# Reordered GpSimd schedule of the fast path: split mean correction, finer and earlier record gathers, and looser pacing of the gather queue

A Trainium2 kernel in raw Bass, reviewed for correctness before it was run.

## The reference

~~~python
import numpy as np
import jax
import jax.numpy as jnp
def _softmax(x, axis=-1):
    return jax.nn.softmax(x, axis=axis)
def _gelu(x):
    return jax.nn.gelu(x, approximate=True)
def _silu(x):
    return jax.nn.silu(x)
def _sigmoid(x):
    return jax.nn.sigmoid(x)
def _layernorm(x, axis=-1, eps=1e-05):
    m = jnp.mean(x, axis=axis, keepdims=True)
    v = jnp.var(x, axis=axis, keepdims=True)
    return (x - m) / jnp.sqrt(v + eps)
def _scatter_add(tgt, idx, src, axis=0):
    return tgt.at[idx].add(src)
def _segment_sum(src, seg, n):
    return jax.ops.segment_sum(src, seg, n)
kernel_name = 'mk_adj_preln_d2_adj_r2_2c888b'
def setup_inputs(seed: int=0):
    np.random.seed(seed)
    _w = jnp.asarray
    def _rec_inputs():
        import jax
        import jax.numpy as jnp
        _gk = jax.random.key(seed)
        x = -0.001003 + 1 * jax.random.normal(jax.random.fold_in(_gk, 1), (6144, 128), jnp.float32)
        _a = jax.random.bernoulli(jax.random.fold_in(_gk, 2), 0.000325521, (6144, 6144))
        adj = _a.astype(jnp.int32)
        return (x, adj)
    x, adj = _rec_inputs()
    def _L0_gnn_setup():
        import jax, jax.numpy as jnp
        import numpy as np
        M = 6144
        N = 6144
        D = 128
        TEMPERATURE = 0.07
        NEG_PAD = jnp.float32(-2 ** 32 + 1)
        key = jax.random.key(seed)
        k1, k2, k3, k4 = jax.random.split(key, 4)
        xx_anchor = jax.random.normal(k1, (M, D), dtype=jnp.float32)
        inp = jax.random.normal(k2, (N, D), dtype=jnp.float32)
        adj = (jax.random.uniform(k3, (M, N)) < 0.002).astype(jnp.int32)
        limit = jnp.sqrt(6.0 / (D + D)).astype(jnp.float32)
        weight = jax.random.uniform(k4, (D, D), minval=-limit, maxval=limit, dtype=jnp.float32)
        return {'xx_anchor': xx_anchor, 'input': inp, 'adj': adj, 'weight': weight}
    _L0_gnn_all = _L0_gnn_setup()
    _L0_gnn_in = {k: v for k, v in _L0_gnn_all.items() if k in ('input', 'weight')}
    del _L0_gnn_all
    def _L1_gnn_setup():
        import jax, jax.numpy as jnp
        import numpy as np
        N = 4096
        IN = 128
        OUT = 128
        THR = 0.0001
        ALPHA = 0.2
        NEG = -1000000000.0
        key = jax.random.key(seed)
        k1, k2, k3, k4 = jax.random.split(key, 4)
        inp = jax.random.normal(k1, (N, IN), jnp.float32)
        W = jax.random.normal(k2, (IN, OUT), jnp.float32) * (1.414 * np.sqrt(2.0 / (IN + OUT)))
        a = jax.random.normal(k3, (2 * OUT, 1), jnp.float32) * (1.414 * np.sqrt(2.0 / (2 * OUT + 1)))
        adj = jax.random.randint(k4, (N, N), 0, 2, jnp.int32)
        return {'input': inp, 'W': W, 'a': a, 'adj': adj, 'M': N}
    _L1_gnn_all = _L1_gnn_setup()
    _L1_gnn_in = {k: v for k, v in _L1_gnn_all.items() if k in ('W', 'a')}
    del _L1_gnn_all
    return {'x': x, 'adj': adj, 'L0_gnn_input': _L0_gnn_in['input'], 'L0_gnn_weight': _L0_gnn_in['weight'], 'L1_gnn_W': _L1_gnn_in['W'], 'L1_gnn_a': _L1_gnn_in['a']}
def reference(x, adj, L0_gnn_input, L0_gnn_weight, L1_gnn_W, L1_gnn_a):
    import jax
    import jax.numpy as jnp
    def _L0_gnn_ref(xx_anchor, input, adj, weight):
        import jax, jax.numpy as jnp
        import numpy as np
        M = 6144
        N = 6144
        D = 128
        TEMPERATURE = 0.07
        NEG_PAD = jnp.float32(-2 ** 32 + 1)
        anchor_adj = jnp.einsum('md,de,ne->mn', xx_anchor, weight, input)
        scores = jnp.where(adj > 0, anchor_adj, NEG_PAD)
        atten = jax.nn.softmax(scores / TEMPERATURE, axis=1)
        return atten @ input
    def _L1_gnn_ref(input, W, a, adj, M):
        import jax, jax.numpy as jnp
        import numpy as np
        N = 4096
        IN = 128
        OUT = 128
        THR = 0.0001
        ALPHA = 0.2
        NEG = -1000000000.0
        h = input @ W
        a_src = a[:OUT, 0]
        a_dst = a[OUT:, 0]
        e = jax.nn.leaky_relu((h[:M] @ a_src)[:, None] + (h @ a_dst)[None, :], negative_slope=ALPHA)
        valid = (adj[:M] > 0) & (h.sum(axis=1) != 0)[None, :]
        att = jax.nn.softmax(jnp.where(valid, e, NEG), axis=1)
        att = jnp.where(valid, att, 0.0)
        L = valid.sum(axis=1).astype(h.dtype)
        top = att.max(axis=1)
        attention = jnp.where(att >= THR, att, 0.0) * L[:, None]
        attention = jnp.where((top > THR)[:, None], attention, 0.0)
        h_prime = attention @ h
        return jax.nn.elu(h[:M] + h_prime)
    h = jnp.maximum(_layernorm(x, axis=-1), 0.0)
    x = x + _L0_gnn_ref(h, L0_gnn_input, adj, L0_gnn_weight)
    h = jnp.maximum(_layernorm(x, axis=-1), 0.0)
    x = x + _L1_gnn_ref(h, L1_gnn_W, L1_gnn_a, adj, 6144)
    return x
_drawn_inputs = setup_inputs
def setup_inputs(seed=0):
    import zlib
    import numpy as np
    out = dict(_drawn_inputs(seed))
    spreads = {}
    factors = {}
    for name, (base, spread) in spreads.items():
        noise = np.random.default_rng([zlib.crc32(name.encode()), seed]).standard_normal(out[name].shape)
        drawn = base * np.exp(spread * noise) if base else spread * noise
        out[name] = jnp.asarray(drawn.astype(out[name].dtype))
    for name, factor in factors.items():
        out[name] = (out[name] * factor).astype(out[name].dtype)
    return out
~~~

## The kernel before

This version passed the check below.

Parts that the change does not touch are left out, as marked.

~~~python
import concourse.bass as bass
from concourse import mybir
import itertools
from contextlib import ExitStack
F32 = mybir.dt.float32
BF16 = mybir.dt.bfloat16
I32 = mybir.dt.int32
U32 = mybir.dt.uint32
U8 = mybir.dt.uint8
F8 = mybir.dt.float8e4
ALU = mybir.AluOpType
ACT = mybir.ActivationFunctionType
AX = mybir.AxisListType.X
P = 128
EPS = 1e-5
TEMPERATURE = 0.07
NEG_PAD = float(-2 ** 32 + 1)
NEG = -1000000000.0
THR = 0.0001
ALPHA = 0.2
RSQRT_SEED = float(0x5F3759DF)
LIMIT = 0
# ... lines 23 to 44 left out
def dense_path(nc, x, adj, inp, w0, w1, a, out):
    N, D = x.shape
    T = N // P
    C = 512
    NC = N // C
    Q = C // P
# ... lines 51 to 54 left out
    with ExitStack() as ctx:
        def sb(name, shape, dt=F32):
            return ctx.enter_context(nc.sbuf_tensor("d_" + name, shape, dt))
        def sem(name):
            return ctx.enter_context(nc.semaphore("d_" + name))
        x_all = sb("x_all", [P, T, D])
        key_in = sb("key_in", [P, D])
        values = sb("values", [P, T, D])
# ... lines 63 to 94 left out
        def pb(name):
            return ctx.enter_context(nc.psum_tensor("d_" + name, [P, C], F32))
# ... lines 97 to 103 left out
        with nc.Block() as block:
            @block.sync
            def _(sp):
                sp.dma_start(x_all[:], x_v).then_inc(loaded, 16)
                sp.dma_start(values[:], inp_v).then_inc(loaded, 16)
                sp.dma_start(w_sb[:, 0, :], w0).then_inc(loaded, 16)
# ... lines 110 to 159 left out
        def attention(layer):
# ... lines 161 to 170 left out
            with nc.Block() as block:
# ... lines 172 to 187 left out
                def _(dve):
                    link = Chain(dve, chain)
                    with dve.Fori(0, T) as t:
                        xt = x_all[:, t, :]
                        if layer == 0:
                            layer_norm_relu(link, xt).then_inc(hid_r, 1)
# ... lines 194 to 238 left out
                        else:
                            link(nc.vector.scalar_tensor_tensor(z[:], out_ps[:, 0:D], factor[:], values[:, t, :],
                                                                ALU.mult, ALU.add))
                            nc.vector.tensor_scalar(zneg[:], z[:], 0.0, None, ALU.min).then_inc(z_r, 1)
                            link(nc.vector.tensor_scalar(z[:], z[:], 0.0, -1.0, ALU.max, ALU.add))
                            dve.wait_ge(e_r, t + 1)
# ... lines 245 to 311 left out
        with nc.Block() as block:
            @block.vector
            def _(dve):
                link = Chain(dve, chain)
                with dve.Fori(0, T) as t:
                    layer_norm_relu(link, x_all[:, t, :]).then_inc(hid_r, 1)
                    dve.wait_ge(parts_r, t + 1)
                    link(nc.vector.tensor_scalar(col_valid[:, bass.ds(t * P, P)], out_ps[:, 0:P], 0.0, None,
# ... lines 320 to 330 left out
                    nc.tensor.matmul(tp_ps[1][:, 0:P], hid_t[:], w_sb[:, 1, :], start=True, stop=True)
                    nc.tensor.matmul(tp_ps[1][:, P:2 * P], w_sb[:, 1, :], hid_t[:], start=True,
                                     stop=True).then_inc(both_r, 1)
                    pe.wait_ge(both_kept, 2 * t + 2)
                    pe.wait_ge(valid_kept, t + 1)
                    nc.tensor.matmul(sm_ps[:, 0:P], a_dst_b[:], proj_t[:], start=True, stop=True)
                    nc.tensor.matmul(out_ps[:, 0:P], ones[:], proj_t[:], start=True, stop=True)
                    nc.tensor.matmul(sm_ps[:, 2 * P:2 * P + 1], proj_t[:], a_sb[:, 0:1], start=True,
                                     stop=True).then_inc(parts_r, 1)
            @block.scalar
            def _(act):
                with act.Fori(0, T) as t:
                    act.wait_ge(hid_turned, t + 1)
                    nc.scalar.copy(hid_t[:], tp_ps[0][:, 0:P]).then_inc(hid_kept, 1)
                    act.wait_ge(both_r, t + 1)
                    nc.scalar.copy(values[:, t, :], tp_ps[1][:, 0:P]).then_inc(both_kept, 1)
                    nc.scalar.copy(proj_t[:], tp_ps[1][:, P:2 * P]).then_inc(both_kept, 1)
                    act.wait_ge(parts_r, t + 1)
                    nc.scalar.copy(keys_t[:, bass.ds(t * P, P)], sm_ps[:, 0:P]).then_inc(parts_kept, 1)
                    nc.scalar.copy(src_all[:, bass.ds(t, 1)], sm_ps[:, 2 * P:2 * P + 1]).then_inc(parts_kept, 1)
                    act.wait_ge(parts_kept, 2 * t + 2)
        attention(1)
        stored = sem("stored")
        with nc.Block() as block:
            @block.sync
            def _(sp):
                sp.dma_start(out_v, x_all[:]).then_inc(stored, 16)
                sp.wait_ge(stored, 16)
def fast_path(nc, x, adj, inp, w0, w1, a, out, overflow):
    N, D = x.shape
    T = N // P
    B = 4
    SIZES = [B] * (T // B)
    PART = 16
    NB = len(SIZES)
    FROM = [sum(SIZES[:b]) for b in range(NB)]
    FOLD = 512
    BLOCKS = N // FOLD
    G = 3
    THIRD = N // G
    TB = THIRD // FOLD
    RING = 4
    QUARTERS = 4
    NKEY = QUARTERS * 8
    LEVELS = 3
    SLOTS = 16
    BG = B * G
    LW = 2 * SLOTS + 1
    LP = LW + 1
    FEW = 4
    REC = D + 3
    BIAS_E = 127
    FAR = 1e30
    KEY_BITS = 9
    SMALL = 448
    PIECES = 3
    RW = PIECES * SLOTS
    GAP = 512.0
    Q = 8
    NQ = T // Q
    QG = Q * G
    PK = 3 * PIECES + 1
    inp_v = inp.rearrange("(p t) d -> p t d", p=P)
    a_v = a.rearrange("(k d) o -> d (k o)", k=2)
    tables = [nc.dram_tensor(f"table{g}", [THIRD, REC], F32, kind="Internal").ap() for g in range(G)]
    def rows_of(tensor, b, start=0):
        t0, size = FROM[b] - start, SIZES[b]
        return tensor[t0 * P:(t0 + size) * P, :].rearrange("(p j) d -> p j d", j=size)
    def table_of(b):
        g = FROM[b] * P // THIRD
        return rows_of(tables[g], b, g * THIRD // P)
    def last_of(g):
        return max(b for b in range(NB) if FROM[b] * P < (g + 1) * THIRD)
    ctx = ExitStack()
    with ctx:
        def sb(name, shape, dt=F32):
            return ctx.enter_context(nc.sbuf_tensor(name, shape, dt))
        def sem(name):
            return ctx.enter_context(nc.semaphore(name))
        def bank(name):
            return ctx.enter_context(nc.psum_tensor(name, [P, 512], F32))
        x_all = sb("x_all", [P, T, D])
        E0 = sb("E0", [P, T, REC])
        arena = sb("arena", [P, 2 * T * REC])
        inp_sb = E0[:].rearrange("p t c -> p (t c)")[:, 0:T * D].rearrange("p (t d) -> p t d", d=D)
        ring = arena[:, 0:RING * THIRD].bitcast(I32).rearrange("p (r c) -> p r c", r=RING)
        sign = arena[:, RING * THIRD:RING * THIRD * 3 // 2].bitcast(BF16).rearrange("p (r c) -> p r c", r=RING)
        E = [E0[:]] + [arena[:, i * T * REC:(i + 1) * T * REC].rearrange("p (t c) -> p t c", c=REC) for i in range(2)]
        X_late = arena[:, T * REC:T * REC + BG * D].rearrange("p (e d) -> p e d", d=D)
        R_all = sb("R_all", [P, T * G, P], F8)
        RT_all = sb("RT_all", [P, T * G, P], F8)
        ohs_all = sb("ohs_all", [P, T * G, SLOTS], BF16)
        idx_all = sb("idx_all", [P, T * G], U32)
        idx_near = sb("idx_near", [P, T, G], U32)
        src_all = sb("src_all", [P, T])
        pen_all = sb("pen_all", [P, T, SLOTS], BF16)
        empty_all = sb("empty_all", [P, T])
        keys = sb("keys", [P, 2, B, QUARTERS, 8], I32)
        cand = sb("cand", [P, B, LEVELS, NKEY])
        lists = sb("lists", [P, B, SLOTS])
        lists3 = sb("lists3", [P, 2, B, G, LP], BF16)
# ... lines 432 to 449 left out
        X = sb("X", [P, 2, BG, D])
        mean_w = sb("mean_w", [P, B, D])
        g_r = sb("g_r", [P, B, D])
        g3 = sb("g3", [P, PIECES, B, D], BF16)
# ... lines 454 to 506 left out
        K = [bank("K0"), bank("K1")]
        SA, SB = bank("SA"), bank("SB")
# ... lines 509 to 520 left out
        ws_kept, mean_kept, inp_summed, empty_r, mean_added, RT_r = (sem(s) for s in (
            "ws_kept", "mean_kept", "inp_summed", "empty_r", "mean_added", "RT_r"))
        signed, folded, keys_used = sem("signed"), sem("folded"), sem("keys_used")
        deg_r, pref_r, R_r, lists_r, lists_kept = sem("deg_r"), sem("pref_r"), sem("R_r"), sem("lists_r"), sem("lists_kept")
        idx_r = sem("idx_r")
# ... lines 526 to 532 left out
        table_stored = [sem("table_stored0"), sem("table_stored1")]
        hx_r, hx_turned, hx_kept, g_made, g_high, g3_r = (sem(s) for s in (
            "hx_r", "hx_turned", "hx_kept", "g_made", "g_high", "g3_r"))
        over_r, over_sum = sem("over_r"), sem("over_sum")
        E_r = [[sem(f"E{g}_r{i}") for i in range(NQ)] for g in range(G)]
        h2_r = [sem("h2_r0"), sem("h2_r1")]
        take_r, rows2_r, cen2, ex2_r, pk_r, shares2_r, d2_r, exp2_e_r, RTp2_r, att2_r, z_r, e_r, out_r, out_stored = (
            sem(s) for s in ("take_r", "rows2_r", "cen2", "ex2_r", "pk_r", "shares2_r", "d2_r", "exp2_e_r", "RTp2_r",
                             "att2_r", "z_r", "e_r", "out_r", "out_stored"))
        def tiles(b):
            return bass.ds(FROM[b], SIZES[b])
        def edges(b):
            return bass.ds(FROM[b] * G, SIZES[b] * G)
        def wait(eng, s, value):
            if value > 0:
# ... lines 548 to 578 left out
        RPARTS = [sum((SIZES[k] * G + 3) // 4 for k in range(b)) for b in range(NB + 1)]
# ... lines 580 to 584 left out
        def halves(j):
            return [b for b in range(NB) if FROM[b] // B == j]
        def rows4(j):
            return bass.ds(j * B, B)
# ... lines 589 to 592 left out
        with nc.Block() as block:
            @block.sync
            def _(sp):
# ... lines 596 to 598 left out
                for n in range(NB):
                    for u in range(SIZES[n]):
                        for third in range(G):
                            load = (FROM[n] + u) * G + third
                            wait(sp, signed, load - RING + 1)
                            sp.dma_start(ring[:, load % RING, :],
                                         rows_of(adj, n)[:, u, third * THIRD:(third + 1) * THIRD]
                                         ).then_inc(adj_loaded[load % RING], 16)
                            if load == RING - 1:
# ... lines 608 to 610 left out
                                full = (NB - 2) * B
                                sp.dma_start(x_all[:, 0:full, :].rearrange("p (b j) d -> p b j d", j=B),
                                             x[0:full * P, :].rearrange("(b p j) d -> p b j d", p=P, j=B)
                                             ).then_inc(x_loaded, 16)
                                for b in (NB - 2, NB - 1):
                                    sp.dma_start(x_all[:, tiles(b), :], rows_of(x, b)).then_inc(x_loaded, 16)
                            if load == 2 * RING - 1:
                                sp.dma_start(inp_sb, inp_v).then_inc(inp_loaded, 16)
# ... lines 619 to 624 left out
                def own(j):
                    for b in halves(j):
                        at = FROM[b] - j * B
                        sp.dma_start(hs[:, j % 2, at:at + SIZES[b], :], table_of(b)).then_inc(h2_r[j % 2], 16)
                own(0)
                own(1)
                for j in range(T // B):
# ... lines 632 to 635 left out
                    for b in halves(j):
                        sp.dma_start(rows_of(out, b), x_all[:, tiles(b), :]).then_inc(out_stored, 16)
                sp.wait_ge(out_stored, 16 * NB)
            @block.gpsimd
            def _(pool):
                link = Chain(pool, pool_chain)
                pool.memset(half_c[:], -0.5)
                pool.memset(bits[:], 0.0)
                pool.memset(key_one[:], 0.0)
                link(pool.memset(key_add[:], 0.0))
                for b in range(BLOCKS):
                    last = pool.affine_select(out=bits[:, b, :], in_=bits[:, b, :], compare_op=ALU.not_equal,
                                       fill=float(FOLD // 2 << b), base=0, pattern=[[-1, P]], channel_multiplier=1)
                link(last)
                link(pool.memset(key_one[0:1, :], 1.0))
                link(pool.memset(key_one[32:33, :], 1.0))
                link(pool.memset(key_add[0:1, :], float(FOLD // 2 << BLOCKS)))
                pool.iota(key_add[32:33, :], pattern=[[1, FOLD]], base=-(FOLD // 2), channel_multiplier=0,
                          allow_small_or_imprecise_dtypes=True).then_inc(key_const, 1)
                pool.wait_ge(key_const, 1)
                pool.memset(ident[:], 0.0)
                pool.memset(tri_lt[:], 1.0)
                pool.memset(tri_le[:], 1.0)
                pool.memset(ones[:], 1.0)
                pool.memset(a_sb[:, 2:3], 1.0)
                pool.memset(cum[:, G, :], 0.0)
                pool.memset(hs[:], 0.0)
                pool.memset(step_of[:], 0.0)
                link(pool.memset(zero_c[:], 0.0))
                pool.affine_select(out=ident[:], in_=ident[:], compare_op=ALU.not_equal, fill=1.0, base=0,
                                   pattern=[[-1, P]], channel_multiplier=1)
                link(pool.affine_select(out=step_of[:], in_=step_of[:], compare_op=ALU.not_equal, fill=1.0, base=0,
                                        pattern=[[-1, P]], channel_multiplier=1))
                pool.affine_select(out=step_of[:], in_=step_of[:], compare_op=ALU.not_equal, fill=-1.0, base=1,
                                   pattern=[[-1, P]], channel_multiplier=1)
                pool.affine_select(out=tri_lt[:], in_=tri_lt[:], compare_op=ALU.is_gt, fill=0.0, base=0,
                                   pattern=[[1, P]], channel_multiplier=-1)
                pool.affine_select(out=tri_le[:], in_=tri_le[:], compare_op=ALU.is_ge, fill=0.0, base=0,
                                   pattern=[[1, P]], channel_multiplier=-1)
                pool.iota(iota_b[:], pattern=[[1, P]], base=0, channel_multiplier=0,
                          allow_small_or_imprecise_dtypes=True)
                pool.iota(slot_of[:], pattern=[[0, BG], [-1, SLOTS]], base=0, channel_multiplier=1,
                          allow_small_or_imprecise_dtypes=True).then_inc(pool_const, 1)
                pool.wait_ge(pool_const, 1)
                link.reset()
                def neighbours(b, first, last):
                    pool.wait_ge(idx_r, b + 1)
                    if b < NB - 1:
                        wait(pool, att_r, b - 1)
                    for e in range(first, last):
                        at = FROM[b] * G + e
                        pool.indirect_dma_start(
                            out=x_of(b)[:, e, :], out_offset=None, in_=inp,
                            in_offset=bass.IndirectOffsetOnAxis(ap=idx_all[:, at:at + 1], axis=0)
                        ).then_inc(X_r[b], 16)
                def mean(b):
                    if b == 0:
                        pool.wait_ge(mean_kept, 1)
                    pool.wait_ge(hx_r, b + 1)
                    pool.wait_ge(empty_r, b + 1)
                    size = SIZES[b]
                    link(pool.tensor_tensor(mean_w[:, 0:size], mean_b[:].unsqueeze(1).broadcast_to([P, size, D]),
                                            empty_all[:, tiles(b)].unsqueeze(2).broadcast_to([P, size, D]), ALU.mult))
                    pool.tensor_tensor(x_all[:, tiles(b), :], x_all[:, tiles(b), :], mean_w[:, 0:size], ALU.add
                                       ).then_inc(mean_added, 1)
                    pool.wait_ge(mean_added, b + 1)
                def records(g, i):
                    for t in range(i * Q, (i + 1) * Q):
                        pool.indirect_dma_start(
                            out=E[g][:, t, :], out_offset=None, in_=tables[g],
                            in_offset=bass.IndirectOffsetOnAxis(ap=idx_near[:, t, g:g + 1], axis=0)
                        ).then_inc(E_r[g][i], 16)
                        if t % FEW == FEW - 1:
                            pool.wait_ge(E_r[g][i], 16 * (t - i * Q + 1))
                def third_stored(g):
                    for q in range(2):
                        pool.wait_ge(table_stored[q], 16 * len(range(q, last_of(g) + 1, 2)))
                EARLY = 8
                HALF = BG // 2
                for n in range(1, NB):
                    neighbours(n - 1, 0, HALF)
                    if n >= 2:
                        mean(n - 2)
                    neighbours(n - 1, HALF, BG)
                    if n == EARLY:
                        pool.wait_ge(inp_summed, 1)
                        third_stored(0)
                    if n >= EARLY:
                        records(0, n - EARLY)
                pool.wait_ge(folded, T * G)
                third_stored(1)
                records(1, 0)
                records(1, 1)
                mean(NB - 2)
                neighbours(NB - 1, 0, HALF)
                mean(NB - 1)
                neighbours(NB - 1, HALF, BG)
                for i in range(2, NQ):
                    records(1, i)
                for i in range(NB - EARLY, NQ):
                    records(0, i)
                third_stored(2)
                for i in range(NQ):
                    records(2, i)
            @block.scalar
            def _(act):
                link = Chain(act, act_chain)
                act.wait_ge(key_const, 1)
                def convert(n, c):
                    load = FROM[n] * G + c
                    act.wait_ge(adj_loaded[load % RING], (load // RING + 1) * 16)
                    wait(act, folded, load - RING + 1)
                    nc.scalar.activation(sign[:, load % RING, :], ring[:, load % RING, :], ACT.Sign, bias=half_c[:],
                                         scale=1.0).then_inc(signed, 1)
                def hidden_x(b):
                    act.wait_ge(ln_x_r, (FROM[b] + SIZES[b] - 1) // PART + 1)
                    wait(act, hx_turned, b)
                    for t in range(SIZES[b]):
                        tile = FROM[b] + t
                        last = nc.scalar.activation(hx[:, t, :], x_all[:, tile, :], ACT.Relu,
                                                    bias=shift_x[:, tile:tile + 1], scale=rstd_x[:, tile:tile + 1])
                    last.then_inc(hx_r, 1)
                def keep_turned_x(b):
                    act.wait_ge(hx_turned, b + 1)
                    wait(act, g_made, b)
                    nc.scalar.copy(hx_t[:, 0:SIZES[b]], cols(W0, b)).then_inc(hx_kept, 1)
                def keep_high(b):
                    act.wait_ge(g_made, b + 1)
                    wait(act, spread_r, FROM[b])
                    nc.scalar.copy(g3[:, 0, 0:SIZES[b]], cols(W0, b)).then_inc(g_high, 1)
                def keep_R(b):
                    for i in range(0, SIZES[b] * G, 4):
                        width = min(4, SIZES[b] * G - i)
                        act.wait_ge(R_made, RPARTS[b] + i // 4 + 1)
                        nc.scalar.copy(R_all[:, bass.ds(FROM[b] * G + i, width), :],
                                       one_hot_bank(i // 4)[:, 0:width * P].rearrange("p (e r) -> p e r", r=P),
                                       saturate=False).then_inc(R_r, 1)
                def keep_RT(b):
                    for i in range(0, SIZES[b] * G, 4):
                        width = min(4, SIZES[b] * G - i)
                        act.wait_ge(RT_made, RPARTS[b] + i // 4 + 1)
                        nc.scalar.copy(RT_all[:, bass.ds(FROM[b] * G + i, width), :],
                                       one_hot_bank(parts_of(b) + i // 4)[:, 0:width * P].rearrange("p (e r) -> p e r", r=P),
                                       saturate=False).then_inc(RT_r, 1)
                def keep_h(b):
                    act.wait_ge(h_r, b + 1)
                    wait(act, table_stored[b % 2], 16 * (b // 2))
                    nc.scalar.copy(hs[:, b % 2, 0:SIZES[b], 0:D], cols(W1, b)).then_inc(h_kept, 1)
                def exponent(b):
                    act.wait_ge(centred, b + 1)
                    nc.scalar.activation(ex[:, 0:SIZES[b]], sc[:, 0:SIZES[b]], ACT.Exp, bias=zero_c[:],
                                         scale=1.0 / TEMPERATURE).then_inc(ex_r, 1)
                def exponent_of_edges(b):
                    act.wait_ge(d_r, b + 1)
                    nc.scalar.activation(x_e[:, 0:SIZES[b] * G], d_e[:, 0:SIZES[b] * G], ACT.Exp, bias=zero_c[:],
                                         scale=1.0 / TEMPERATURE).then_inc(exp_e_r, 1)
                def hidden(b):
                    act.wait_ge(ln_r, b + 1)
                    wait(act, hid_turned, b)
                    for t in range(SIZES[b]):
                        last = nc.scalar.activation(hid[:, t, :], x_all[:, FROM[b] + t, :], ACT.Relu,
                                                    bias=shift[:, t:t + 1], scale=rstd[:, t:t + 1])
                    last.then_inc(hid_r, 1)
# ... lines 799 to 848 left out
                def exponent2_of_edges(i):
                    act.wait_ge(d2_r, i + 1)
                    nc.scalar.activation(x2_e, u_e.rearrange("p t g -> p (t g)"), ACT.Exp, bias=zero_c[:],
                                         scale=1.0).then_inc(exp2_e_r, 1)
                for i in range(NQ + 2):
                    if 0 <= i - 1 < NQ:
                        exponent2_of_edges(i - 1)
                    if 0 <= i - 2:
                        elu_parts(2 * (i - 2))
                    if i < NQ:
                        exponent2(i)
                    if 0 <= i - 2:
                        elu_parts(2 * (i - 2) + 1)
            @block.vector
            def _(dve):
# ... lines 864 to 872 left out
                def find(b, u):
                    tile = FROM[b] + u
                    dve.wait_ge(folded, G * (tile + 1))
                    w = FOLD // QUARTERS
                    for q in range(QUARTERS):
                        last = nc.vector.max(keys[:, b % 2, u, q, :], K[tile % 2][:, q * w:(q + 1) * w])
                    last.then_inc(keys_used, 1)
                def decode(b):
                    q, size = b % 2, SIZES[b]
                    w = size * NKEY
                    dve.wait_ge(keys_used, FROM[b] + size)
                    kk = keys[:, q, 0:size].rearrange("p b q e -> p (b q e)")
                    copy(code_f[:, 0:w], kk)
# ... lines 886 to 914 left out
                def spread_lists(b):
                    q, size = b % 2, SIZES[b]
                    ts(pen_all[:, tiles(b), :], above[:, 0, 0:size], -1.0, FAR, ALU.add, ALU.mult)
                    tt(over_list[:, 0:size], over_list[:, 0:size], lists[:, 0:size, SLOTS - 1], ALU.max)
                    ts(empty_all[:, tiles(b)], cum[:, 0, 0:size], 0.0, None, ALU.is_equal).then_inc(empty_r, 1)
                    per_third = lists[:, 0:size].unsqueeze(2).broadcast_to([P, size, G, SLOTS])
                    link(copy(lists3[:, q, 0:size, :, 0:SLOTS], per_third))
# ... lines 922 to 932 left out
                def columns_of_edges(b):
# ... lines 934 to 944 left out
                    for g in range(G):
                        last = ts(idx_near[:, tiles(b), g], idx_f[:, 0:n_e].rearrange("p (b g) -> p b g", g=G)[:, :, g],
                                  float(g * THIRD + 1), float(-g * THIRD - 1), ALU.max, ALU.add)
                    last.then_inc(idx_r, 1)
                def record(b):
                    q, size = b % 2, SIZES[b]
                    dve.wait_ge(h_r, b + 1)
                    part = small_of(b).rearrange("p (b c) -> p b c", c=3)
                    copy(src_all[:, tiles(b)], part[:, :, 0])
                    link(ts(cap[:, 0:size], part[:, :, 2], 0.0, 2 * FAR, ALU.not_equal, ALU.mult))
                    dve.wait_ge(h_kept, b + 1)
                    dst = hs[:, q, 0:size, D + 2]
                    pieces = hs_b[:, q, 0:size]
                    link(stt(dst, cap[:, 0:size], -FAR, part[:, :, 1], ALU.add, ALU.min))
                    link(copy(pieces[:, :, 2 * D], dst))
                    link(tt(dst_w[:, 0:size], dst, pieces[:, :, 2 * D], ALU.subtract))
                    link(copy(pieces[:, :, 2 * D + 1], dst_w[:, 0:size]))
                    tt(pieces[:, :, 2 * D + 2], dst_w[:, 0:size], pieces[:, :, 2 * D + 1], ALU.subtract).then_inc(rec_r, 1)
                def score(b):
                    n_e = SIZES[b] * G
                    dve.wait_ge(X_r[b], n_e * 16)
                    for t in range(SIZES[b]):
                        dve.wait_ge(spread_r, FROM[b] + t + 1)
                        prod = spread_bank(t)[:, 0:G * P].rearrange("p (g d) -> p g d", g=G)
                        link(tt(prod, prod, x_of(b)[:, t * G:(t + 1) * G, :], ALU.mult))
                        last = nc.vector.reduce_sum(s_e[:, b % 2, t * G:(t + 1) * G], prod, AX)
                        last.then_inc(spread_used, 1)
                def pieces_of_scores(b):
                    n_e = SIZES[b] * G
                    s, parts = s_e[:, b % 2, 0:n_e], s3[:, 0:n_e]
                    dve.wait_ge(spread_used, FROM[b] + SIZES[b])
                    link(copy(parts[:, :, 0], s))
                    link(tt(s_w[:, 0:n_e], s, parts[:, :, 0], ALU.subtract))
# ... lines 978 to 987 left out
                def centre(b):
# ... lines 989 to 991 left out
                    link(nc.vector.reduce_sum(score_, SB[:, 0:size * RW].rearrange("p (b c s) -> p b s c", b=size, c=PIECES), AX))
                    link(tt(score_, score_, pen_all[:, tiles(b), :], ALU.add))
                    link(nc.vector.reduce_max(top, score_, AX))
                    tt(score_, score_, mi[:, 0:size, 0:1].broadcast_to([P, size, SLOTS]), ALU.subtract).then_inc(centred, 1)
# ... lines 996 to 1025 left out
                def norms_of_x(k):
                    part = bass.ds(k * PART, PART)
                    for t in range(PART):
                        last = nc.vector.bn_stats(stats[:, t, :], x_all[:, k * PART + t, :])
                    link(last)
                    for t in range(PART):
# ... lines 1032 to 1037 left out
                def add_attention(b):
                    dve.wait_ge(mean_added, b + 1)
                    dve.wait_ge(att_r, b + 1)
                    link(tt(x_all[:, tiles(b), :], x_all[:, tiles(b), :], cols(att_of(b), b), ALU.add))
                    for t in range(SIZES[b]):
                        last = nc.vector.bn_stats(stats[:, t, :], x_all[:, FROM[b] + t, :])
                    link(last)
                    for t in range(SIZES[b]):
# ... lines 1046 to 1115 left out
                def take(i):
                    for g in range(G):
                        dve.wait_ge(E_r[g][i], Q * 16)
                        pieces = E[g][:, rows8(i), D:D + 2].bitcast(BF16)[:, :, 0:PIECES]
                        last = tt(sel[i % 2][:, :, g], ohs_all[:, edges8(i), :].rearrange("p (t g) s -> p t g s", g=G)[:, :, g, :]
# ... lines 1121 to 1147 left out
                def differences2(i):
# ... lines 1149 to 1156 left out
                    link(tt(u_e, u_e, m[:, :, :, 1], ALU.subtract))
                    ts(u_e, u_e, 0.0, None, ALU.min).then_inc(d2_r, 1)
                def weights2(i):
                    dve.wait_ge(exp2_e_r, i + 1)
# ... lines 1161 to 1172 left out
                def result(j):
                    dve.wait_ge(z_r, j + 1)
                    link(stt(x_all[:, rows4(j), :], z[j % 2], 0.0, x_all[:, rows4(j), :], ALU.max, ALU.add))
                    dve.wait_ge(e_r, j + 1)
                    stt(x_all[:, rows4(j), :], zr[j % 2], -1.0, x_all[:, rows4(j), :], ALU.add, ALU.add).then_inc(out_r, 1)
                for i in range(NQ + 2):
                    e1, e2 = 0 <= i - 1 < NQ, 0 <= i - 2
                    if i < NQ:
                        take(i)
                    if e1:
                        differences2(i - 1)
                    if e2:
                        add_own(2 * (i - 2))
                    if i < NQ:
                        centre2(i)
                    if e1:
                        weights2(i - 1)
                        shares2(2 * (i - 1))
                    if e2:
                        add_own(2 * (i - 2) + 1)
                        result(2 * (i - 2))
                    if i < NQ:
                        norm2(i)
                    if e1:
# ... lines 1197 to 1202 left out
            def _(pe):
                mm, tr = nc.tensor.matmul, nc.tensor.transpose
                pe.wait_ge(key_const, 1)
                def fold(n, c):
                    tile, third = FROM[n] + c // G, c % G
                    load = tile * G + third
                    if third == 0:
# ... lines 1210 to 1214 left out
                    for j in range(TB):
                        last = mm(bank_[:], bits[:, third * TB + j, :], sign[:, load % RING, j * FOLD:(j + 1) * FOLD],
                                  start=False, stop=(third == G - 1 and j == TB - 1))
                    last.then_inc(folded, 1)
                def spread(b, t):
                    pe.wait_ge(g3_r, b + 1)
                    pe.wait_ge(R_r, RPARTS[b + 1])
                    pe.wait_ge(RT_r, RPARTS[b + 1])
                    wait(pe, spread_used, FROM[b] + t // 3)
                    for g in range(G):
                        for c in range(PIECES):
                            last = mm(spread_bank(t)[:, g * P:(g + 1) * P], R_all[:, (FROM[b] + t) * G + g, :],
                                      g3[:, c, t, :], start=(c == 0), stop=(c == PIECES - 1))
                    last.then_inc(spread_r, 1)
# ... lines 1229 to 1236 left out
                def make_R(b):
                    pe.wait_ge(below_r, b + 1)
                    wait(pe, spread_used, FROM[b])
                    for i in range(0, SIZES[b] * G, 4):
                        width = min(4, SIZES[b] * G - i)
                        if i // 4 >= 2:
                            pe.wait_ge(R_r, RPARTS[b] + i // 4 - 1)
                        mm(one_hot_bank(i // 4)[:, 0:width * P], step_of[:],
                           below[:, i:i + width].rearrange("p e r -> p (e r)"), start=True, stop=True).then_inc(R_made, 1)
                def make_RT(b):
                    n = parts_of(b)
                    for k in range(n):
                        width = min(4, SIZES[b] * G - 4 * k)
                        if n + k - 2 < n:
                            pe.wait_ge(R_r, RPARTS[b] + n + k - 1)
# ... lines 1252 to 1257 left out
                def edges_lists(b):
                    pe.wait_ge(R_r, RPARTS[b + 1])
                    pe.wait_ge(lists3_r, b + 1)
                    for t in range(SIZES[b]):
                        for g in range(G):
                            e = t * G + g
                            last = mm(SA[:, e * LW:(e + 1) * LW], R_all[:, FROM[b] * G + e, :],
                                      lists3[:, b % 2, t, g, 0:LW], start=True, stop=True)
                    last.then_inc(lists_r, 1)
                def rows(b):
                    pe.wait_ge(so_r, b + 1)
                    pe.wait_ge(RT_r, RPARTS[b + 1])
                    for t in range(SIZES[b]):
                        for g in range(G):
                            e = t * G + g
                            last = mm(SB[:, t * RW:(t + 1) * RW], RT_all[:, FROM[b] * G + e, :],
                                      pick3[:, e].rearrange("p c s -> p (c s)"), start=(g == 0), stop=(g == G - 1))
                    last.then_inc(rows_r, 1)
                def edge_shares(b):
                    pe.wait_ge(p_r, b + 1)
                    for t in range(SIZES[b]):
                        for g in range(G):
                            e = t * G + g
                            at = B * RW + e * 2 * PIECES
                            last = mm(SB[:, at:at + 2 * PIECES], R_all[:, FROM[b] * G + e, :],
                                      mi3[:, t].rearrange("p c k -> p (c k)"), start=True, stop=True)
                    last.then_inc(pe_r, 1)
# ... lines 1285 to 1294 left out
                def turn_hx(b):
                    pe.wait_ge(hx_r, b + 1)
                    wait(pe, g3_r, b)
                    wait(pe, spread_used, FROM[b])
                    for t in range(SIZES[b]):
                        last = tr(W0[:, t * P:(t + 1) * P], hx[:, t, :], ident[:])
# ... lines 1301 to 1312 left out
                def project_hid(b):
                    pe.wait_ge(hid_kept, b + 1)
                    pe.wait_ge(lists_kept, min(b + 3, NB))
                    wait(pe, rec_r, b)
                    for t in range(SIZES[b]):
# ... lines 1318 to 1389 left out
                def attend2(j):
# ... lines 1391 to 1396 left out
                    last.then_inc(att2_r, 1)
                for i in range(NQ + 2):
                    if 0 <= i - 1 < NQ:
                        edge_shares2(i - 1)
                    if 0 <= i - 2:
                        attend2(2 * (i - 2) + 1)
                    if i < NQ:
                        rows2(i)
                    if 0 <= i - 1 < NQ:
                        attend2(2 * (i - 1))
def build(nc, *args):
    with nc.sbuf_tensor("overflow", [P, 1], I32) as overflow:
# ... lines 1409 to 1413 left out
INPUTS = ["x", "adj", "L0_gnn_input", "L0_gnn_weight", "L1_gnn_W", "L1_gnn_a"]
def kernel(**inputs):
# ... lines 1416 to 1420 left out
    for name in INPUTS:
        array = np.ascontiguousarray(inputs[name])
        arrays["in_" + name] = array
        args.append(nc.dram_tensor("in_" + name, array.shape, mybir.dt.from_np(array.dtype), kind="ExternalInput").ap())
    out = nc.dram_tensor("out_x", arrays["in_x"].shape, F32, kind="ExternalOutput").ap()
# ... lines 1426 to 1429 left out
~~~

## The change

The change keeps the GpSimd queue busy while the adjacency matrix is still being folded. The mean correction is split into a scaling part and an adding part, which are placed between groups of four neighbour gathers. Layer-2 record gathers of the first third are issued in groups of four, paced by `folded`, so that nearly all of them finish before the last batch. A new constant `SPARE` lets one gather stay in flight while the next group is issued, and the tail is reordered so that the last batch's neighbour rows go ahead of the remaining records.

~~~diff
--- before.py
+++ after.py
@@ -377,8 +377,9 @@
     BG = B * G
     LW = 2 * SLOTS + 1
     LP = LW + 1
     FEW = 4
+    SPARE = 1
     REC = D + 3
     BIAS_E = 127
     FAR = 1e30
     KEY_BITS = 9
@@ -687,57 +688,65 @@
                         pool.indirect_dma_start(
                             out=x_of(b)[:, e, :], out_offset=None, in_=inp,
                             in_offset=bass.IndirectOffsetOnAxis(ap=idx_all[:, at:at + 1], axis=0)
                         ).then_inc(X_r[b], 16)
-                def mean(b):
+                def scale_mean(b):
                     if b == 0:
                         pool.wait_ge(mean_kept, 1)
-                    pool.wait_ge(hx_r, b + 1)
                     pool.wait_ge(empty_r, b + 1)
                     size = SIZES[b]
                     link(pool.tensor_tensor(mean_w[:, 0:size], mean_b[:].unsqueeze(1).broadcast_to([P, size, D]),
                                             empty_all[:, tiles(b)].unsqueeze(2).broadcast_to([P, size, D]), ALU.mult))
-                    pool.tensor_tensor(x_all[:, tiles(b), :], x_all[:, tiles(b), :], mean_w[:, 0:size], ALU.add
+                def add_mean(b):
+                    pool.wait_ge(hx_r, b + 1)
+                    pool.tensor_tensor(x_all[:, tiles(b), :], x_all[:, tiles(b), :], mean_w[:, 0:SIZES[b]], ALU.add
                                        ).then_inc(mean_added, 1)
                     pool.wait_ge(mean_added, b + 1)
-                def records(g, i):
-                    for t in range(i * Q, (i + 1) * Q):
+                def records(g, first, last):
+                    for t in range(first, last):
                         pool.indirect_dma_start(
                             out=E[g][:, t, :], out_offset=None, in_=tables[g],
                             in_offset=bass.IndirectOffsetOnAxis(ap=idx_near[:, t, g:g + 1], axis=0)
-                        ).then_inc(E_r[g][i], 16)
+                        ).then_inc(E_r[g][t // Q], 16)
                         if t % FEW == FEW - 1:
-                            pool.wait_ge(E_r[g][i], 16 * (t - i * Q + 1))
+                            pool.wait_ge(E_r[g][t // Q], 16 * (t % Q + 1 - SPARE))
                 def third_stored(g):
                     for q in range(2):
                         pool.wait_ge(table_stored[q], 16 * len(range(q, last_of(g) + 1, 2)))
                 EARLY = 8
-                HALF = BG // 2
                 for n in range(1, NB):
-                    neighbours(n - 1, 0, HALF)
+                    neighbours(n - 1, 0, 4)
                     if n >= 2:
-                        mean(n - 2)
-                    neighbours(n - 1, HALF, BG)
+                        scale_mean(n - 2)
+                    neighbours(n - 1, 4, 8)
+                    if n >= 2:
+                        add_mean(n - 2)
+                    neighbours(n - 1, 8, BG)
                     if n == EARLY:
                         pool.wait_ge(inp_summed, 1)
                         third_stored(0)
                     if n >= EARLY:
-                        records(0, n - EARLY)
+                        for k in range(3):
+                            first = 12 * (n - EARLY) + 4 * k
+                            if first + 4 <= FROM[n]:
+                                pool.wait_ge(folded, min((FROM[n] + SIZES[n]) * G + 2 * k + 2, T * G))
+                                records(0, first, first + 4)
                 pool.wait_ge(folded, T * G)
+                scale_mean(NB - 2)
+                add_mean(NB - 2)
+                neighbours(NB - 1, 0, 4)
+                scale_mean(NB - 1)
+                neighbours(NB - 1, 4, 8)
+                add_mean(NB - 1)
+                neighbours(NB - 1, 8, BG)
                 third_stored(1)
-                records(1, 0)
-                records(1, 1)
-                mean(NB - 2)
-                neighbours(NB - 1, 0, HALF)
-                mean(NB - 1)
-                neighbours(NB - 1, HALF, BG)
-                for i in range(2, NQ):
-                    records(1, i)
-                for i in range(NB - EARLY, NQ):
-                    records(0, i)
+                records(1, 0, 3 * Q)
+                records(0, FROM[NB - 1], T)
                 third_stored(2)
-                for i in range(NQ):
-                    records(2, i)
+                records(2, 0, 3 * Q)
+                for i in range(3, NQ):
+                    for g in (1, 2):
+                        records(g, i * Q, (i + 1) * Q)
             @block.scalar
             def _(act):
                 link = Chain(act, act_chain)
                 act.wait_ge(key_const, 1)
~~~

## The check

The check is the build for the chip, then a run in the instruction-level simulator with its race detector on. The run must end, and the outputs must be finite and agree with the reference within bounds. The ways it can end:

A. it passes
B. a data race: two accesses to the same memory (SBUF, PSUM or DRAM) that nothing orders, a PSUM bank conflict among them
C. a semaphore race: a wait that different increments can meet, or an increment or clear that is not ordered with a wait and can change what the wait sees
D. deadlock or hang: instructions wait on each other for ever, whether the build finds the cycle, the simulator stops, or the run times out
E. NaN or inf turns up in an output or on the way
F. wrong values: finite, but they differ from the reference by more than the check allows
G. a read of memory that was never written or still holds another tile's data, or an access out of bounds
H. the build refuses the kernel: no space, an operand or instruction that the hardware rules do not allow, or a check of the builder such as low-precision accumulation
I. the chip stops the program with an error

## The review, before the run

Constants: T = 48, NB = 12, B = 4, G = 3, Q = 8, NQ = 6, FEW = 4, SPARE = 1.

**Coverage of records.**
- For n = 8..11, `first = 12 * (n - EARLY) + 4 * k` gives 0..8, 12..20, 24..32 and 36, 40. The value 44 is refused because 48 > `FROM[11]` = 44.
- `records(0, FROM[NB - 1], T)` adds 44..47. Thirds 1 and 2 get 0..23, then i = 3..5.
- Every tile is gathered once, so each `E_r[g][i]` ends at 128. That is what `dve.wait_ge(E_r[g][i], Q * 16)` in `take` needs.

**Index readiness.** At trip n, `neighbours(n - 1, ...)` has waited for `idx_r` >= n, which covers tiles below 4n. The largest tile used is 11, 23, 35 and 43 for n = 8..11, so this is safe. The last four tiles come after `neighbours(NB-1)`.

**Aliases.**
- E0 over `inp_sb` is still behind `inp_summed`.
- E[1] and `X_late` over ring are still behind `pool.wait_ge(folded, T * G)`.
- E[2] tiles 0..11 overlie `X_late`. `third_stored(2)` needs batch 11's table, which comes after `add_attention(11)` and hence after `att_r` and the score reads.

**Mean split.**
- `scale_mean` needs only `mean_kept` and `empty_r`.
- `add_mean` keeps the `hx_r` wait before it overwrites `x_all`.
- `mean_w` is reused only after `pool.wait_ge(mean_added, b + 1)`. Its write goes through `link` before the read. No race is found.

**Deadlock.**
- Trip n now waits for `folded` up to 12(n+1)+6, so it needs half of the next batch's folds before trip n+1 issues `neighbours(n)` and the mean of n-1.
- The K banks for those two tiles need only `find(n, 2)` and `find(n, 3)`.
- `idx_r` n+1 itself needs batch n's folds, decode and lists, so consumers of trip n+1 come late in that step.
- The PE, ACT and DVE step loops are not shown, so a small risk remains. The last trip's wait is clipped to 144, the value already waited for before the change.

**Pacing wait (least trust).**
- The line is now `pool.wait_ge(E_r[g][t // Q], 16 * (t % Q + 1 - SPARE))`.
- At t % 8 = 3, four gathers with nothing ordering them have been issued on one semaphore, 64 counts in total, and the wait asks for 48.
- At t % 8 = 7, 128 counts have been issued and the wait asks for 112. Up to five gathers may then be in flight.
- The Trainium skill's DMA page says that a transfer's increments come from up to 16 engines finishing independently. It also says that two transfers in flight on one semaphore can satisfy a wait meant for the earlier one.
- So 48 can be met by any three of the four gathers, or by a mixture of partial counts. The wait does not identify which transfers it covers.
- The old wait asked for 64 of 64 and 128 of 128, which only one set of increments can meet.
- The visible DMA waits elsewhere keep that discipline: `adj_loaded` per ring slot, `X_r[b]` per batch, `table_stored` by parity with `keep_h` ordering the next store, and `h2_r` by parity.
- No data depends on the pacing wait, because `take` waits for the full 128. Wrong values or a data race are therefore unlikely. A detector that checks semaphore waits themselves should still object, first at `records(0, 0, 4)` in trip n = 8.

**Numerics and build.** No arithmetic, shape, dtype or allocation changes. The sum of `x_all` and `mean_w` is the same.

Chances: A 23%, B 4%, C 60%, D 9%, E 0.5%, F 1%, G 1%, H 1%, I 0.5%.

Forecast: C

## The result

The version failed with a semaphore race.

~~~text
SemaphoreRace: Pool (I-884) waits for semaphore $178 E0_r0 >= 48, which can be met by Pool (I-873) (incremented it to 16), Pool (I-876) (incremented it to 32), Pool (I-879) (incremented it to 48) and also by Pool (I-876) (incremented it to 32), Pool (I-879) (incremented it to 48), Pool (I-882) (incremented it to 64): on hardware the wait may pass after either.
~~~

## The repair

A later version passed the same check. Against the failing version:

~~~diff
--- before.py
+++ after.py
@@ -372,19 +372,19 @@
     RING = 4
     QUARTERS = 4
     NKEY = QUARTERS * 8
     LEVELS = 3
     SLOTS = 16
     BG = B * G
     LW = 2 * SLOTS + 1
     LP = LW + 1
     FEW = 4
-    SPARE = 1
+    SPARE = 0
     REC = D + 3
     BIAS_E = 127
     FAR = 1e30
     KEY_BITS = 9
     SMALL = 448
     PIECES = 3
     RW = PIECES * SLOTS
     GAP = 512.0
     Q = 8
~~~

## Why

The fault is in `records`. Each gather ends in `.then_inc(E_r[g][t // Q], 16)`, and after every fourth gather the queue runs `pool.wait_ge(E_r[g][t // Q], 16 * (t % Q + 1 - SPARE))` with the new `SPARE = 1`.

The first call in Pool's program order is in trip n = 8 with k = 0. There `first = 12 * (n - EARLY) + 4 * k` is 0, and `first + 4 <= FROM[n]` reads 4 <= 32, so `records(0, 0, 4)` runs. It issues the gathers for t = 0, 1, 2 and 3, all on `E_r[0][0]`, whose name is `E0_r0`. No wait stands between them.

At t = 3 the test `t % FEW == FEW - 1` holds. The wait asks for 16 * (3 + 1 - 1) = 48, while 64 has been issued. On `E0_r0` the only other pacing wait is at t = 7 and asks for 112, so the reported wait for 48 is this one.

The message lists four incrementing instructions: I-873, I-876, I-879 and I-882. These are the four gathers, and I-884 is the wait. Nothing orders the gathers' completions, so 48 may come from the first three or from the last three. The wait cannot say which gather is still in flight, and that is the race reported.

The same formula gives 48 or 112 at every pacing wait of all three thirds. The tool reports one of them; the others rest on the arithmetic and are not run separately.

The repair is the single line `SPARE = 0`. The waits become 64 at t % 8 = 3 and 128 at t % 8 = 7. At the first, exactly four gathers have been issued on the semaphore. At the second, exactly eight have been, and the last four of those went out only after 64 was met. Each wait then needs every increment issued so far, so only one set can meet it.

The version before the change had the same values in `16 * (t - i * Q + 1)`, and it passed. The new calls keep them, because `t % Q` is the old `t - i * Q` and the tiles of each third are still issued in ascending order without gaps; every `first` is a multiple of 4, so a group never straddles a wait.

This is a cure of the race and not a way round the check: the ambiguity is gone. The price is the overlap that `SPARE` was to give. One way to keep a gather in flight would be a separate semaphore for each in-flight slot (not run).

The rest of the change has nothing to do with the failure. The split into `scale_mean` and `add_mean`, the groups of four paced by `folded`, and the new tail order are all unchanged by the repair, and the repaired version passed. That run also shows that they cause no deadlock and no data race in that version.

The evidence does not settle what the pacing wait protects. `take` waits for `Q * 16`, which is the whole count, so the gathered data does not rest on it. A limit on gathers outstanding on the GpSimd queue is a likely purpose, but no line shown says so.

## On a chip

The ambiguity is real on a chip: the message says the wait may pass after either set, and the Trainium skill's page "DMA: Bandwidth & Descriptors" says that transfers sharing a semaphore can fill each other's count. By the code shown, the gathered records would still be right, since `dve.wait_ge(E_r[g][i], Q * 16)` asks for all 128 counts, so the effect would be a looser bound on gathers in flight. Whether that looser bound could do harm by itself is not shown.

## The review in hindsight

The forecast was right in letter, line and place: it named `records(0, 0, 4)` in trip n = 8, which is where the message falls. The deciding step was to set the wait against what had been issued: "64 counts in total, and the wait asks for 48". It then noted that "48 can be met by any three of the four gathers". Separating this from the data was also sound, since `take` waits for the full 128.

One statement is too narrow: "Up to five gathers may then be in flight". It assumes that the 16 missing counts belong to a single gather. On the review's own premise of partial counts, they can be spread over several gathers on the semaphore, up to all eight at the wait for 112, so more than five could be outstanding once the next four are issued. This does not change the verdict.

The deadlock doubt over the `folded` waits was left open because the step loops are not shown. The repaired version keeps those waits and passed.

## What to carry to other kernels

When a DMA wait is loosened to leave some transfers in flight, compare the awaited value with the total issued on that semaphore at that point. If it is smaller and nothing orders the transfers among themselves, different increments can meet it, and a wait that only paces a queue is reported just the same. Two options to check against are a wait on the issuing queue for everything issued so far on that semaphore, as in the pacing waits of the passing versions here, and the skill's DMA page's advice of one semaphore per in-flight slot. Where another engine does the waiting, count also what may be issued before its wait passes.
